# A change to a kernel

A Trainium2 kernel in raw Bass. Each change is traced through the code before it is run; then its result is given, and at the end why.

## The inputs

From the reference program:

~~~python
kernel_name = 'mk_macaron_d1_jaxref_r8_f1ea65'
~~~

The reference program's inputs, by name, type and shape:

~~~text
L0_attn_x: float32 [16, 512, 128]
L0_attn_w_q: float32 [128, 1024]
L0_attn_w_k: float32 [128, 1024]
L0_attn_w_v: float32 [128, 1024]
L0_attn_w_proj: float32 [1024, 128]
L0_attn_b_proj: float32 [128]
L0_attn_ln_gamma: float32 [128]
L0_attn_ln_beta: float32 [128]
L0_ffn_w_gate: float32 [352, 128]
L0_ffn_w_up: float32 [352, 128]
L0_ffn_w_down: float32 [128, 352]
~~~

## The kernel

This version passes the check below. Parts that the changes do not touch are left out, as marked.

~~~python
from contextlib import ExitStack
import concourse.bass as bass
from concourse import mybir
F32 = mybir.dt.float32
F32R = mybir.dt.float32r
ALU = mybir.AluOpType
ACT = mybir.ActivationFunctionType
AX = mybir.AxisListType
B, S, D = 16, 512, 128
NH, HD = 16, 64
PAIRS = NH // 2
NP = B * PAIRS
FF = 352
T = S // 128
# ... lines 15 to 17 left out
FP = 384
# ... lines 19 to 23 left out
class Mem:
    def __init__(self, nc, ctx):
        self.nc, self.ctx = nc, ctx
    def sb(self, name, shape, dt=F32):
        return self.ctx.enter_context(self.nc.sbuf_tensor(name, shape, dt))
    def ps(self, name, shape):
        return self.ctx.enter_context(self.nc.psum_tensor(name, shape, F32))
    def sem(self, name):
        return self.ctx.enter_context(self.nc.semaphore(name))
# ... lines 33 to 36 left out
def there(n, count):
    return not isinstance(n, int) or 0 <= n < count
def wait(eng, sem, count):
    if not isinstance(count, int) or count > 0:
        eng.wait_ge(sem, count)
class Norms:
# ... lines 43 to 55 left out
    def stats_of(self, nc, src, k, i):
        for t in range(T):
            ins = nc.vector.bn_stats(self.stats[i][:, k * T + t, :], src[:, t * D:(t + 1) * D])
        ins.then_inc(self.st, 1)
    def moments(self, nc, dve, c, groups, i, slots, eps):
# ... lines 61 to 65 left out
        v.tensor_tensor(mv[:, 2, :], stats[:, :, 2], stats[:, :, 5], ALU.add).then_inc(self.mom, 1)
        dve.wait_ge(self.mom, 3 * c + 1)
        v.tensor_scalar(self.mean[i][:, b], mv[:, 0, :], 0.5, None, ALU.mult)
        v.tensor_tensor(mv[:, 1, :], mv[:, 1, :], mv[:, 1, :], ALU.mult).then_inc(self.mom, 1)
        dve.wait_ge(self.mom, 3 * c + 2)
        v.scalar_tensor_tensor(mv[:, 2, :], mv[:, 1, :], D / 4.0, mv[:, 2, :], ALU.mult, ALU.add).then_inc(self.mom, 1)
        dve.wait_ge(self.mom, 3 * c + 3)
        for k in slots:
            ins = v.tensor_scalar(self.var[i][:, k * T:k * T + T], self.mv[i][:, 2, k * T:k * T + T],
                                  1.0 / D, eps[k], ALU.mult, ALU.add)
        ins.then_inc(self.ve, 1)
# ... lines 77 to 80 left out
    def shift(self, nc, dve, c, i, slots):
        b = slice(slots[0] * T, slots[-1] * T + T)
        dve.wait_ge(self.rs, c + 1)
        nc.vector.scalar_tensor_tensor(self.off[i][:, b], self.mean[i][:, b], -1.0, self.rstd[i][:, b],
                                       ALU.mult, ALU.mult).then_inc(self.sh, 1)
    def apply(self, nc, k, i, dst, src):
        for t in range(T):
            ins = nc.scalar.activation(dst[:, t * D:(t + 1) * D], src[:, t * D:(t + 1) * D], ACT.Identity,
                                       scale=self.rstd[i][:, k * T + t:k * T + t + 1],
                                       bias=self.off[i][:, k * T + t:k * T + t + 1])
        ins.then_inc(self.out[k], 1)
class Quant:
# ... lines 93 to 105 left out
    def maxima(self, nc, src, i):
        nc.vector.tensor_reduce(self.amax[i][:, 0:src.shape[1] // BLK], blocks(src), AX.X, ALU.max,
                                apply_absolute_value=True).then_inc(self.s_amax, 1)
    def scales(self, nc, dve, c, i, n):
        dve.wait_ge(self.s_amax, c + 1)
        nc.vector.tensor_scalar(self.scale[i][:, 0:n], self.amax[i][:, 0:n], -SIXTH, -1e-12, ALU.mult, ALU.min)
        nc.vector.tensor_scalar(self.scale_tie[i][:, 0:n], self.amax[i][:, 0:n], SIXTH_TIE, 1e-12,
                                ALU.mult, ALU.max).then_inc(self.s_scales, 1)
    def inverses(self, nc, dve, c, i, n):
        dve.wait_ge(self.s_scales, c + 1)
        nc.vector.reciprocal(self.inv[i][:, 0:n], self.scale_tie[i][:, 0:n]).then_inc(self.s_inv, 1)
    def divide(self, nc, pool, c, src, i, n):
        pool.wait_ge(self.s_inv, c + 1)
        nc.gpsimd.tensor_tensor(blocks(self.val[i][:, 0:n * BLK]), src, per_block(self.inv[i][:, 0:n], n),
                                ALU.mult).then_inc(self.scaled, 1)
# ... lines 121 to 124 left out
    def add(self, nc, dve, c, i, n):
        dve.wait_ge(self.s_magic, c + 1)
        nc.vector.scalar_tensor_tensor(self.val[i][:, 0:n * BLK], self.magic[i][:, 0:n * BLK], LEAST,
                                       self.val[i][:, 0:n * BLK], ALU.max, ALU.add).then_inc(self.added, 1)
    def subtract(self, nc, dve, c, i, n):
        dve.wait_ge(self.added, c + 1)
        nc.vector.scalar_tensor_tensor(self.val[i][:, 0:n * BLK], self.magic[i][:, 0:n * BLK], LEAST,
                                       self.val[i][:, 0:n * BLK], ALU.max, ALU.subtract).then_inc(self.grid, 1)
    def rescale(self, nc, pool, c, dst, i, n):
# ... lines 134 to 137 left out
        else:
            t = dst.shape[1]
            val = val.rearrange("p (t b i) -> p t b i", t=t, i=BLK)
            scale = scale.rearrange("p (t b i) -> p t b i", t=t, i=1).broadcast_to([128, t, n // t, BLK])
        nc.gpsimd.tensor_tensor(dst, val, scale, ALU.mult).then_inc(self.quant, 1)
def make_program(nc, x_in, w_q, w_k, w_v, w_proj, b_proj, gamma_in, beta_in, w_gate, w_up, w_down, out):
    v, a, g, pe_ = nc.vector, nc.scalar, nc.gpsimd, nc.tensor
    x_g = x_in.rearrange("b (t p) d -> b p t d", p=128)
    out_g = out.rearrange("b (t p) d -> b p t d", p=128)
    with ExitStack() as whole:
        mem = Mem(nc, whole)
        ident = mem.sb("ident", [128, 128])
        neg_half = mem.sb("neg_half", [128, 2 * T])
        gamma = mem.sb("gamma", [128, D])
        beta = mem.sb("beta", [128, D])
        bproj = mem.sb("bproj", [128, D])
        wguT = mem.sb("wguT", [128, 2, FP])
        wdT = mem.sb("wdT", [128, FT, D])
# ... lines 156 to 165 stand in the diff
        s_wraw = mem.sem("s_wraw")
        def ffn_block(last):
            tag = "L" if last else "F"
            LAG_N, LAG_A, LAG_H, LAG_B, LAG_C = (0, 1, 2, 3, 4) if last else (4, 0, 1, 2, 3)
            LOOP = range(3, B // 2)
            with ExitStack() as scope:
                m = Mem(nc, scope)
# ... lines 173 to 179 stand in the diff
                xqT = [m.sb(f"{tag}xqT{i}", [128, S]) for i in two]
                sg = [m.sb(f"{tag}sg{i}", [128, FF]) for i in two]
                h = [m.sb(f"{tag}h{i}", [128, T * FF]) for i in two]
                q = [m.sb(f"{tag}q{i}", [128, T, FP]) for i in two]
                hqT = [m.sb(f"{tag}hqT{i}", [128, FT, S]) for i in two]
                xout = [m.sb(f"{tag}xout{i}", [128, T * D]) for i in two]
                pT = m.ps(f"{tag}pT", [128, 512])
                pD = m.ps(f"{tag}pD", [128, 512])
                pGU = m.ps(f"{tag}pGU", [128, 2, 2, 512])
                pH = [m.ps(f"{tag}pH{i}", [128, 512]) for i in two]
# ... lines 190 to 192 left out
                EPS = (1e-5, 1e-6 if last else 1e-5)
# ... lines 194 to 215 left out
                W0 = 0 if last else 1
                NW = FT * FP
                def y_of(c):
                    return Y[:, bass.ds(c, 1), :].rearrange("p o n -> p (o n)")
                def tiles(ap):
                    return ap.rearrange("p (t d) -> p t d", t=T)
                def each_tile(ap):
                    return ap[:, :].rearrange("p (o d) -> p o d", o=1).broadcast_to([128, T, D])
                def steps(eng, step):
                    def body(j):
                        for par in two:
                            step(j, par)
                    for j in range(LOOP.start):
                        body(j)
                    with eng.Fori(LOOP.start, LOOP.stop) as j:
                        body(j)
                    for j in range(LOOP.stop, LOOP.stop + 2):
# ... lines 233 to 242 stand in the diff
                    @block.sync
                    def _(sp):
                        if not last:
                            wraw = h[1][:, 0:NW].rearrange("p (k f) -> p k f", k=3)
                            sp.wait_ge(s_pad, 1)
                            for k, w in enumerate((w_gate, w_up)):
                                sp.dma_start(wraw[:, k, 0:256].rearrange("p (t d) -> p t d", t=2),
                                             w[0:256, :].rearrange("(t p) d -> p t d", p=128)).then_inc(s_wraw, 16)
                                sp.dma_start(wraw[0:FF - 256, k, 256:384], w[256:FF, :]).then_inc(s_wraw, 16)
                            sp.dma_start(wraw[:, 2, 0:FF], w_down).then_inc(s_wraw, 16)
                            for i in two:
                                sp.dma_start(tiles(xin[i][:, :]), x_g[i]).then_inc(s_x[i], 16)
                            for dst, src in ((gamma, gamma_in), (beta, beta_in), (bproj, b_proj)):
                                sp.dma_start(dst[:, :], src.rearrange("(a d) -> a d", a=1).broadcast_to([128, D])).then_inc(s_const, 16)
                            for c in range(B):
                                sp.dma_start(tiles(Y[:, c, :]), x_g[c]).then_inc(s_xy, 16)
                            for k, w in enumerate((w_q, w_k, w_v)):
                                sp.dma_start(w_raw[:, k, :], w).then_inc(s_raw, 16)
                            sp.wait_ge(s_const, 48)
                            sp.wait_ge(s_xy, 16 * B)
                        else:
                            for i in two:
                                sp.dma_start(x1in[i][:, :], x1[i]).then_inc(s_x[i], 16)
                        def step(j, par):
                            c, i = stage(j, par, 0)
                            if there(c + 2, B) and there(c, B):
                                if last:
                                    sp.wait_ge(s_x2, c + 1)
                                    sp.dma_start(x1in[i][:, :], x1[bass.ds(c + 2, 1)].rearrange("o p n -> (o p) n")).then_inc(s_x[i], 16)
                                else:
                                    sp.wait_ge(norms.out[0], c + 1)
                                    sp.dma_start(tiles(xin[i][:, :]),
                                                 x_g[bass.ds(c + 2, 1)].rearrange("o p t d -> (o p) t d")).then_inc(s_x[i], 16)
                            c, i = stage(j, par, LAG_C)
                            if there(c, B):
                                sp.wait_ge(s_res, c + 1)
                                if last:
                                    sp.dma_start(out_g[bass.ds(c, 1)].rearrange("o p t d -> (o p) t d"),
                                                 tiles(xout[i][:, :])).then_inc(s_out[i], 16)
                                else:
                                    sp.dma_start(x1[bass.ds(c, 1)].rearrange("o p n -> (o p) n"),
# ... lines 284 to 289 left out
                        with sp.Fori(LOOP.start, LOOP.stop - 1) as j:
# ... lines 291 to 293 left out
                        for i in two:
                            sp.wait_ge(s_out[i], 16 * (B // 2))
                    @block.vector
                    def _(dve):
                        if not last:
                            dve.wait_ge(s_wraw, 80)
                            qh.maxima(nc, h[1][:, 0:NW], 1)
                            qh.scales(nc, dve, 0, 1, NW // BLK)
                            qh.inverses(nc, dve, 0, 1, NW // BLK)
                            qh.add(nc, dve, 0, 1, NW // BLK)
                            qh.subtract(nc, dve, 0, 1, NW // BLK)
                        else:
                            dve.wait_ge(s_const, 48)
                        def step(j, par):
                            (cN, iN), (cA, iA), (cH, iH), (cB, iB) = (
# ... lines 309 to 319 stand in the diff
                                    v.tensor_tensor(h[iH][:, t * FF:(t + 1) * FF], sg[t % 2][:, :],
                                                    pGU[:, t % 2, 1, 0:FF], ALU.mult).then_inc(s_h, 1)
                            if tB:
                                dve.wait_ge(s_h, 4 * cB + 4)
                                qh.maxima(nc, h[iB][:, :], iB)
                                qh.scales(nc, dve, cB + W0, iB, k)
                                qh.inverses(nc, dve, cB + W0, iB, k)
                            if tA:
                                if last:
# ... lines 329 to 332 left out
                            if tN:
                                if not last:
                                    dve.wait_ge(s_res, cN + 1)
                                norms.stats_of(nc, y_of(cN) if last else xout[iN][:, :], 1, par)
                            if tA or tN:
                                if isinstance(j, int):
                                    groups = sum(min(max(c + 1, 0), B) for c in (cA, cN))
# ... lines 340 to 343 left out
                            if tA or tN:
                                if not last:
                                    wait(dve, norms.out[1], min(cN - 1, B) if isinstance(cN, int) else cN - 1)
                                norms.shift(nc, dve, 2 * j + par, par, slots(tA, tN))
                            if tB:
                                qh.add(nc, dve, cB + W0, iB, k)
                            if tA:
                                dve.wait_ge(norms.out[0], cA + 1)
                                qx.maxima(nc, xn[iA][:, :], iA)
# ... lines 353 to 358 left out
                            if tN and last:
                                dve.wait_ge(norms.out[1], cN + 1)
                                v.tensor_tensor(tiles(xm[iN][:, :]), tiles(xm[iN][:, :]), each_tile(gamma),
                                                ALU.mult).then_inc(s_gam, 1)
# ... lines 363 to 366 left out
                            if tN and last:
                                dve.wait_ge(s_bet, cN + 1)
                                dve.wait_ge(s_x[iN], 16 * (j + 1))
                                v.tensor_tensor(xin[iN][:, :], xm[iN][:, :], x1in[iN][:, :], ALU.add).then_inc(s_x2, 1)
                        steps(dve, step)
                    @block.gpsimd
                    def _(pool):
                        if not last:
                            g.memset(h[1][:, :], 0.0).then_inc(s_pad, 1)
                            g.memset(ident[:, :], 0.0).then_inc(s_ident, 1)
# ... lines 377 to 386 left out
                        def step(j, par):
                            (cN, iN), (cA, iA), (cB, iB) = (stage(j, par, lag) for lag in (LAG_N, LAG_A, LAG_B))
                            tN, tA, tB = (there(c, B) for c in (cN, cA, cB))
# ... lines 390 to 395 left out
                            if tN and not last:
                                pool.wait_ge(norms.out[1], cN + 1)
                                g.tensor_tensor(tiles(y_of(cN)), tiles(xm[iN][:, :]), each_tile(bproj),
                                                ALU.add).then_inc(s_y, 1)
                            if tB:
                                qh.rescale(nc, pool, cB + W0, q[iB][:, :, 0:FF].rearrange("p t (b i) -> p t b i", i=BLK), iB, T * HB)
                            if tN and last:
                                pool.wait_ge(s_gam, cN + 1)
                                g.tensor_tensor(tiles(xm[iN][:, :]), tiles(xm[iN][:, :]), each_tile(beta),
                                                ALU.add).then_inc(s_bet, 1)
# ... lines 406 to 409 left out
                    def _(act):
                        if not last:
                            qh.magics(nc, act, 0, 1, NW // BLK)
                            for k in range(3):
                                act.wait_ge(s_wT_ps, k + 1)
                                src = (pT, pD, pH[0])[k]
                                dst = wguT[:, k, :] if k < 2 else wdT[:, :, :].rearrange("p t d -> p (t d)")
                                a.activation(dst, src[:, 0:FP], ACT.Copy, scale=1.0 if k < 2 else 0.5).then_inc(s_wT, 1)
                        def step(j, par):
# ... lines 419 to 429 stand in the diff
                                    wait(act, s_h, 4 * cH + t - 1)
                                    a.activation(sg[t % 2][:, :], pGU[:, t % 2, 0, 0:FF], ACT.Silu).then_inc(s_silu, 1)
                            def transposed(tt):
                                if tC:
                                    for t in tt:
                                        act.wait_ge(s_hqT_ps, 4 * cC + t + 1)
                                        a.activation(hqT[iC][:, :, t * 128:(t + 1) * 128],
                                                     pH[t % 2][:, 0:FP].rearrange("p (c k) -> p c k", c=FT),
                                                     ACT.Copy).then_inc(s_hqT, 1)
                            transposed(range(T))
                            if tH:
                                act.wait_ge(s_xqT_ps, cH + 1)
                                a.activation(xqT[iH][:, :], pT[:, :], ACT.Copy).then_inc(s_xqT, 1)
# ... lines 443 to 445 left out
                            if tA:
                                act.wait_ge(norms.sh, 2 * j + par + 1)
                                norms.apply(nc, 0, par, xn[iA][:, :], xin[iA][:, :])
                                if last:
                                    a.activation(y_of(cA), xin[iA][:, :], ACT.Copy).then_inc(s_x2y, 1)
                            silu(1)
                            if tN:
                                if not last:
                                    wait(act, s_y, cN - 1)
                                if not tA:
                                    act.wait_ge(norms.sh, 2 * j + par + 1)
                                norms.apply(nc, 1, par, xm[iN][:, :], y_of(cN) if last else xout[iN][:, :])
                            silu(2)
                            if tC:
                                act.wait_ge(s_down, cC + 1)
                                wait(act, s_out[iC], 16 * (j + (par - LAG_C - iC) // 2))
                                a.activation(xout[iC][:, :], pD[:, :], ACT.Copy).then_inc(s_res, 1)
# ... lines 463 to 465 left out
                            if tN and not last:
                                act.wait_ge(s_nT_ps, cN + 1)
                                a.activation(xhT[:, bass.ds(cN * S, S)], pT[:, :], ACT.Copy).then_inc(s_nT, 1)
                        steps(act, step)
                    @block.tensor
                    def _(pe):
                        def tr(dst, src):
                            return pe_.transpose(dst, src, ident[:, :])
                        if not last:
# ... lines 475 to 477 left out
                            for k in range(3):
                                dst = (pT, pD, pH[0])[k]
                                for c in range(FT):
                                    ins = tr(dst[:, c * 128:(c + 1) * 128], wq[:, k * FP + c * 128:k * FP + (c + 1) * 128])
                                ins.then_inc(s_wT_ps, 1)
                            pe.wait_ge(s_wT, 3)
                        def step(j, par):
                            (cN, iN), (cH, iH), (cC, iC) = (stage(j, par, lag) for lag in (LAG_N, LAG_H, LAG_C))
                            tN, tH, tC = (there(c, B) for c in (cN, cH, cC))
                            def gate_up(tt):
                                if tH:
                                    pe.wait_ge(s_xqT, cH + 1)
                                    for t in tt:
                                        wait(pe, s_h, 4 * cH + t - 1)
                                        for k in range(2):
                                            ins = pe_.matmul(pGU[:, t % 2, k, 0:FF], xqT[iH][:, t * 128:(t + 1) * 128],
                                                             wguT[:, k, 0:FF], start=True, stop=True)
                                        ins.then_inc(s_gu, 1)
                            if tC:
                                pe.wait_ge(qh.quant, cC + W0 + 1)
                                for t in range(T):
                                    wait(pe, s_hqT, 4 * cC + t - 1)
                                    for c in range(FT):
                                        ins = tr(pH[t % 2][:, c * 128:(c + 1) * 128], q[iC][:, t, c * 128:(c + 1) * 128])
                                    ins.then_inc(s_hqT_ps, 1)
                            if tH:
                                pe.wait_ge(qx.quant, cH + 1)
                                wait(pe, s_xqT, cH)
                                if not last:
                                    wait(pe, s_nT, cH + LAG_H - LAG_N)
                                for t in range(T):
                                    ins = tr(pT[:, t * 128:(t + 1) * 128], xq[iH][:, t * 128:(t + 1) * 128])
                                ins.then_inc(s_xqT_ps, 1)
                            gate_up((0, 1))
                            if tC:
                                if last:
                                    pe.wait_ge(s_x2y, cC + 1)
                                elif isinstance(cC, int) and cC == 0:
                                    pe.wait_ge(s_xy, 16 * B)
                                wait(pe, s_res, cC)
                                pe_.matmul(pD[:, :], ident[:, :], y_of(cC), start=True, stop=False)
                                for t in range(T):
                                    pe.wait_ge(s_hqT, 4 * cC + t + 1)
                                    for c in range(FT):
                                        ins = pe_.matmul(pD[:, t * 128:(t + 1) * 128], hqT[iC][:, c, t * 128:(t + 1) * 128],
                                                         wdT[:, c, :], start=False, stop=t == T - 1 and c == FT - 1)
                                ins.then_inc(s_down, 1)
                            gate_up((2, 3))
                            if tN and not last:
                                pe.wait_ge(norms.out[1], cN + 1)
                                pe.wait_ge(s_xqT, min(cH + 1, B) if isinstance(cH, int) else cH + 1)
                                for t in range(T):
                                    ins = tr(pT[:, t * 128:(t + 1) * 128], xm[iN][:, t * 128:(t + 1) * 128])
# ... lines 531 to 539 stand in the diff
    ROUNDS = KT * (NP // GP)
    SCALE = float(HD) ** -0.5
    def half(hd):
        return slice(64 * hd, 64 * hd + 64)
    def steps(eng, body):
        for p in (6, 7):
            body(-1, p, 1)
        for p in range(PAIRS):
            body(0, p, 0)
        with eng.Fori(0, B // 2 - 1) as c:
            for bpar in (1, 0):
                for p in range(PAIRS):
                    body(2 * c + 2 - bpar, p, bpar)
        for p in range(PAIRS):
            body(B - 1, p, 1)
        for p in range(3):
            body(B, p, 0)
    def rounds_at(i):
        if not isinstance(i, int):
# ... lines 559 to 562 left out
    def round_place(p, bpar, r):
        k = r if isinstance(r, int) and r < 4 else p + 4
        return k % 4, (k // 4) % 2, (bpar if k < 8 else 1 - bpar) if k >= 4 else 0
    with ExitStack() as scope:
        m = Mem(nc, scope)
        wp = m.sb("wp", [128, PAIRS, D])
# ... lines 569 to 576 stand in the diff
        KL = [m.sb(f"KL{i}", [128, S], F32R) for i in range(4)]
        SH = [m.sb(f"SH{i}", [128, S], F32R) for i in range(2)]
        VA = [m.sb(f"VA{i}", [128, KT, S]) for i in range(2)]
        E = [[m.sb(f"E{kt}{hd}", [128, S]) for hd in range(2)] for kt in range(KT)]
        ES = [[m.sb(f"ES{i}{hd}", [128, S]) for hd in range(2)] for i in range(2)]
        OT = [m.sb(f"OT{i}", [128, S]) for i in range(4)]
        ON = m.sb("ON", [128, S])
        LROW = m.sb("LROW", [128, S])
        LC = [m.sb(f"LC{i}", [128, 2, 4]) for i in range(2)]
# ... lines 586 to 604 stand in the diff
        s_qhi = m.sem("s_qhi")
        s_khi = m.sem("s_khi")
        s_va = m.sem("s_va")
        s_qlo = m.sem("s_qlo")
# ... lines 609 to 615 stand in the diff
        s_add = m.sem("s_add")
        s_pv = m.sem("s_pv")
        s_ot = m.sem("s_ot")
        s_l = m.sem("s_l")
        s_lrow = m.sem("s_lrow")
        s_lc = m.sem("s_lc")
        s_rec = m.sem("s_rec")
        s_rhi = m.sem("s_rhi")
        s_rlo = m.sem("s_rlo")
        s_rrow = m.sem("s_rrow")
        s_rb = m.sem("s_rb")
        s_norm = m.sem("s_norm")
        s_proj = m.sem("s_proj")
        s_yout = m.sem("s_yout")
        def batch(b):
            return Y[:, bass.ds(b, 1), :].rearrange("p o n -> p (o n)")
        with nc.Block() as block:
# ... lines 633 to 640 stand in the diff
                    if there(i - 2, NP):
                        sp.wait_ge(s_rlo, i - 1)
                        for hl in range(2):
# ... lines 644 to 696 stand in the diff
                def body(b, p, bpar):
                    i = PAIRS * b + p
                    for s in range(KT):
                        if there(i, NP):
                            act.wait_ge(s_scores, 4 * i + s + 1)
                            for hd in range(2):
                                if hd == 0:
                                    wait(act, s_pv, 4 * i - 3 + s)
                                wait(act, s_add, 6 * i - 5 + hd + 2 * max(s - 1, 0))
                                a.activation(E[s][hd][:, :], pS[hd][:, :], ACT.Exp).then_inc(s_exp, 1)
                        if s == 0 and there(i - 1, NP):
                            act.wait_ge(s_pv, 4 * i)
                            wait(act, s_norm, i - 4)
                            a.activation(OT[(p - 1) % 4][:, :], pO[:, :], ACT.Copy).then_inc(s_ot, 1)
                        if s == 0 and there(i + 2, NP):
                            act.wait_ge(s_q, i + 3)
                            a.activation(QH[(p + 2) % 4][:, :], pM[:, :], ACT.Copy, scale=SCALE).then_inc(s_qhi, 1)
                        if s == 1 and there(i + 2, NP):
                            act.wait_ge(s_k, i + 3)
                            a.activation(KH[(p + 2) % 4][:, :], pM[:, :], ACT.Copy).then_inc(s_khi, 1)
# ... lines 717 to 726 stand in the diff
                                act.wait_ge(s_v, r + 1)
                                a.activation(VA[of][:, kt, :], pM[:, :], ACT.Copy).then_inc(s_va, 1)
                steps(act, body)
            @block.vector
            def _(dve):
# ... lines 732 to 797 stand in the diff
                        for hd in range(2):
                            lhs = kk[half(hd), :] if n == 3 else kk[half(hd), cols]
                            ins = pe_.matmul(pS[hd][:, :], lhs, qq[half(hd), :], start=n == 0, stop=n == 3)
                    ins.then_inc(s_scores, 1)
                def for_maxima(x, px, t):
                    if there(x, NP):
                        if t == 0:
                            pe.wait_ge(s_khi, x + 1)
# ... lines 806 to 812 stand in the diff
                    if there(i, NP):
                        of, j = (p // GP) % 2, p % GP
                        if j == 0:
                            pe.wait_ge(s_va, i + kt + 1)
                        if kt == 0:
                            wait(pe, s_ot, i)
                        if not there(i + 1, NP):
                            pe.wait_ge(s_exp, 8 * i + 2 * kt + 2)
                        for hd in range(2):
                            ins = pe_.matmul(pO[half(hd), :], VA[of][:, kt, j * 128 + 64 * hd:j * 128 + 64 * hd + 64],
                                             E[kt][hd][:, :], start=kt == 0, stop=kt == KT - 1)
# ... lines 824 to 833 stand in the diff
                    i = PAIRS * b + p
                    if po == 0:
                        wait(pe, s_yout, bo)
                        pe_.matmul(pY[:, :], ident[:, :], batch(bo), start=True, stop=False)
                    pe.wait_ge(s_norm, i - 2)
                    for t in range(T):
                        for n in range(2):
                            ins = pe_.matmul(pY[half(n), t * 128:(t + 1) * 128],
# ... lines 842 to 898 stand in the diff
def kernel(**inputs):
    import numpy as _np
    import concourse.bacc as _bacc
    from concourse import mybir as _mybir
    from concourse.bass_utils import run_bass_kernel_spmd as _run
    nc = _bacc.Bacc("TRN2", target_bir_lowering=False, num_devices=1)
# ... lines 905 to 909 left out
    args.append(nc.dram_tensor("out_0", (B, S, D), _mybir.dt.float32, kind="ExternalOutput").ap())
# ... lines 911 to 913 left out
~~~

## The check

Each version is built for the chip and then run in the instruction-level simulator with its race detector on. The run must end, and the outputs must be finite and agree with the reference within bounds. A version can fail by a data race, a semaphore race, a deadlock, NaN or inf, wrong values, a read of memory that it has not written, or a refusal by the build. The simulator fills memory that was never written with NaN and refuses most reads of bytes that still belong to an earlier tile.

## Change 1, to the kernel above

~~~diff
--- before.py
+++ after.py
@@ -156,10 +156,7 @@
         x1 = nc.dram_tensor("x1", (B, 128, T * D), F32, kind="Internal").ap()
         Y = mem.sb("Y", [128, B, T * D])
         xhT = mem.sb("xhT", [128, B * S])
-        wqk = mem.sb("wqk", [128, PAIRS, 2, 2, 128], F32R)
-        wv = mem.sb("wv", [128, 2, NH * HD], F32R)
-        s_whi = mem.sem("s_whi")
-        s_wlo = mem.sem("s_wlo")
+        w_raw = mem.sb("w_raw", [128, 3, NH * HD])
         s_raw = mem.sem("s_raw")
         s_ident = mem.sem("s_ident")
         s_const = mem.sem("s_const")
@@ -173,7 +170,6 @@
                 two = range(2)
                 xin = [m.sb(f"{tag}xin{i}", [128, T * D]) for i in two]
                 x1in = [m.sb(f"{tag}x1in{i}", [128, T * D]) for i in two] if last else None
-                w_raw = None if last else m.sb("w_raw", [128, 3, NH * HD])
                 xn = [m.sb(f"{tag}xn{i}", [128, T * D]) for i in two]
                 xm = [m.sb(f"{tag}xm{i}", [128, T * D]) for i in two]
                 xq = [m.sb(f"{tag}xq{i}", [128, T * D]) for i in two]
@@ -233,10 +229,6 @@
                         body(j)
                 def slots(tA, tN):
                     return [0] * tA + [1] * tN
-                def split_of(hl, k):
-                    if k < 2:
-                        return wqk[:, :, k, hl, :]
-                    return wv[:, hl, :].rearrange("p (j n) -> p j n", n=128)
                 def stage(j, par, lag):
                     return 2 * j + par - lag, (par - lag) % 2
                 with nc.Block() as block:
@@ -309,11 +301,6 @@
                                 stage(j, par, lag) for lag in (LAG_N, LAG_A, LAG_H, LAG_B))
                             tN, tA, tH, tB = (there(c, B) for c in (cN, cA, cH, cB))
                             k = T * HB
-                            if not last and isinstance(j, int) and 2 <= 2 * j + par < 5:
-                                kw = 2 * j + par - 2
-                                dve.wait_ge(s_whi, kw + 1)
-                                v.tensor_tensor(split_of(1, kw), w_raw[:, kw, :].rearrange("p (j n) -> p j n", n=128),
-                                                split_of(0, kw).bitcast(F32), ALU.subtract).then_inc(s_wlo, 1)
                             def hidden(t):
                                 if tH:
                                     dve.wait_ge(s_silu, 4 * cH + t + 1)
@@ -419,11 +406,6 @@
                             (cN, iN), (cA, iA), (cH, iH), (cB, iB), (cC, iC) = (
                                 stage(j, par, lag) for lag in (LAG_N, LAG_A, LAG_H, LAG_B, LAG_C))
                             tN, tA, tH, tB, tC = (there(c, B) for c in (cN, cA, cH, cB, cC))
-                            if not last and isinstance(j, int) and 2 <= 2 * j + par < 5:
-                                kw = 2 * j + par - 2
-                                act.wait_ge(s_raw, 48)
-                                a.activation(split_of(0, kw), w_raw[:, kw, :].rearrange("p (j n) -> p j n", n=128),
-                                             ACT.Copy).then_inc(s_whi, 1)
                             def silu(t):
                                 if tH:
                                     act.wait_ge(s_gu, 4 * cH + t + 1)
@@ -531,9 +513,9 @@
                                 ins.then_inc(s_nT_ps, 1)
                         steps(pe, step)
         ffn_block(False)
-        attention(nc, wqk, wv, w_proj, ident, xhT, Y)
+        attention(nc, w_raw, s_raw, w_proj, ident, xhT, Y)
         ffn_block(True)
-def attention(nc, wqk, wv, w_proj, ident, xhT, Y):
+def attention(nc, w_raw, s_raw, w_proj, ident, xhT, Y):
     v, a, g, pe_ = nc.vector, nc.scalar, nc.gpsimd, nc.tensor
     KT = S // 128
     GP = 4
@@ -569,8 +551,7 @@
         ones = m.sb("ones", [128, 128])
         onesr = m.sb("onesr", [128, 128], F32R)
         sel = m.sb("sel", [128, 128], F32R)
-        mask = m.sb("mask", [128, KT])
-        xc = [m.sb(f"xc{i}", [128, 2, S], F32R) for i in range(2)]
+        xf = [m.sb(f"xf{i}", [128, S]) for i in range(2)]
         QH = [m.sb(f"QH{i}", [128, S], F32R) for i in range(4)]
         QL = [m.sb(f"QL{i}", [128, S], F32R) for i in range(4)]
         KH = [m.sb(f"KH{i}", [128, S], F32R) for i in range(4)]
@@ -586,19 +567,17 @@
         REC = [m.sb(f"REC{i}", [128, 2, 4]) for i in range(2)]
         RC = [m.sb(f"RC{i}", [128, 2, 2, 4], F32R) for i in range(2)]
         RROW = m.sb("RROW", [128, S], F32R)
-        nmax = m.sb("nmax", [128, 128])
+        nmax = [m.sb(f"nmax{i}", [128, 2, KT], F32R) for i in range(2)]
         pS = [m.ps(f"pS{i}", [128, S]) for i in range(2)]
         pX = [m.ps(f"pX{i}", [128, S]) for i in range(2)]
         pO = m.ps("pO", [128, S])
         pM = m.ps("pM", [128, S])
         pY = m.ps("pY", [128, S])
-        pR = m.ps("pR", [128, S])
         s_wp = m.sem("s_wp")
         s_one = m.sem("s_one")
         s_zero = m.sem("s_zero")
         s_ones = m.sem("s_ones")
-        s_xhi = m.sem("s_xhi")
-        s_xc = m.sem("s_xc")
+        s_xf = m.sem("s_xf")
         s_q = m.sem("s_q")
         s_k = m.sem("s_k")
         s_v = m.sem("s_v")
@@ -609,7 +588,6 @@
         s_klo = m.sem("s_klo")
         s_xs = m.sem("s_xs")
         s_max = m.sem("s_max")
-        s_mrow = m.sem("s_mrow")
         s_sh = m.sem("s_sh")
         s_scores = m.sem("s_scores")
         s_exp = m.sem("s_exp")
@@ -633,8 +611,9 @@
             @block.sync
             def _(sp):
                 sp.dma_start(wp[:, :, :], w_proj.rearrange("(j p) d -> p j d", p=128)).then_inc(s_wp, 16)
+                sp.dma_start(xf[0][:, :], xhT[:, 0:S]).then_inc(s_xf, 16)
                 sp.wait_ge(s_wp, 16)
-                sp.wait_ge(s_ones, 5)
+                sp.wait_ge(s_ones, 4)
                 def body(b, p, bpar):
                     i = PAIRS * b + p
                     old, new = p % 2, 1 - p % 2
@@ -644,53 +623,43 @@
                             for hd in range(2):
                                 sp.dma_start(RROW[2 * hl + hd:2 * hl + hd + 1, :].bitcast(F32),
                                              RC[old][:, hl, hd, :].bitcast(F32)).then_inc(s_rrow, 16)
+                    if there(i + 1, NP):
+                        sp.wait_ge(s_max, 8 * (i + 2))
+                        for hd in range(2):
+                            sp.dma_start(SH[new][64 * hd:64 * hd + 1, :].bitcast(F32),
+                                         nmax[new][:, hd, :].bitcast(F32)).then_inc(s_sh, 16)
                     if there(i - 1, NP):
                         sp.wait_ge(s_lrow, i)
                         for hd in range(2):
                             sp.dma_start(LC[new][:, hd, :], LROW[64 * hd:64 * hd + 1, :]).then_inc(s_lc, 16)
+                    if p == 1 and there(b + 1, B) and there(b, B):
+                        sp.dma_start(xf[1 - bpar][:, :], xhT[:, bass.ds((b + 1) * S, S)]).then_inc(s_xf, 16)
                 steps(sp, body)
             @block.gpsimd
             def _(pool):
                 g.memset(ones[:, :], 1.0).then_inc(s_one, 1)
                 pool.wait_ge(s_one, 1)
-                def cols(b):
-                    return xhT[:, b * S:(b + 1) * S] if isinstance(b, int) else xhT[:, bass.ds(b * S, S)]
-                def split_hi(b, i):
-                    g.tensor_tensor(xc[i][:, 0, :], cols(b), ones[:, 0:1].broadcast_to([128, S]), ALU.mult).then_inc(s_xhi, 1)
-                def split_lo(b, i):
-                    g.tensor_tensor(xc[i][:, 1, :], cols(b), xc[i][:, 0, :].bitcast(F32), ALU.subtract).then_inc(s_xc, 1)
-                split_hi(0, 0)
-                pool.wait_ge(s_xhi, 1)
-                split_lo(0, 0)
                 def body(b, p, bpar):
                     i = PAIRS * b + p
                     par = p % 2
-                    for s in range(KT):
-                        if s == 0 and p == 1 and there(b + 1, B) and there(b, B):
-                            wait(pool, s_va, i + 3)
-                        if s == 2 and p == 1 and there(b + 1, B) and there(b, B):
-                            pool.wait_ge(s_xhi, b + 2)
-                        if s == 2 and there(i - 2, NP):
-                            pool.wait_ge(s_rec, i - 1)
-                            g.tensor_tensor(RC[par][:, 0, :, :], REC[par][:, :, :],
-                                            ones[:, 0:8].rearrange("p (h t) -> p h t", h=2), ALU.mult).then_inc(s_rhi, 1)
-                            pool.wait_ge(s_rhi, i - 1)
-                            g.tensor_tensor(RC[par][:, 1, :, :], REC[par][:, :, :], RC[par][:, 0, :, :].bitcast(F32),
-                                            ALU.subtract).then_inc(s_rlo, 1)
+                    if there(i - 2, NP):
+                        pool.wait_ge(s_rec, i - 1)
+                        g.tensor_tensor(RC[par][:, 0, :, :], REC[par][:, :, :],
+                                        ones[:, 0:8].rearrange("p (h t) -> p h t", h=2), ALU.mult).then_inc(s_rhi, 1)
+                        pool.wait_ge(s_rhi, i - 1)
+                        g.tensor_tensor(RC[par][:, 1, :, :], REC[par][:, :, :], RC[par][:, 0, :, :].bitcast(F32),
+                                        ALU.subtract).then_inc(s_rlo, 1)
+                    for s in range(1, KT):
                         if s == 1 and there(i, NP):
                             pool.wait_ge(s_exp, 8 * i + 4)
                             wait(pool, s_l, i - 1)
                             for hd in range(2):
                                 g.tensor_tensor(ES[par][hd][:, :], E[0][hd][:, :], E[1][hd][:, :], ALU.add).then_inc(s_add, 1)
-                        if s in (2, 3) and there(i, NP):
+                        if s > 1 and there(i, NP):
                             pool.wait_ge(s_exp, 8 * i + 2 * s + 2)
                             for hd in range(2):
                                 pool.wait_ge(s_add, 6 * i + 2 * s - 3 + hd)
                                 g.tensor_tensor(ES[par][hd][:, :], ES[par][hd][:, :], E[s][hd][:, :], ALU.add).then_inc(s_add, 1)
-                        if s == 1 and p == 1 and there(b + 1, B) and there(b, B):
-                            split_hi(b + 1, 1 - bpar)
-                        if s == 2 and p == 1 and there(b + 1, B) and there(b, B):
-                            split_lo(b + 1, 1 - bpar)
                 steps(pool, body)
             @block.scalar
             def _(act):
@@ -717,10 +686,10 @@
                         if s == 2 and p == 2 and (not isinstance(b, int) or b > 0):
                             act.wait_ge(s_proj, PAIRS * b)
                             a.activation(batch(b - 1), pY[:, :], ACT.Copy).then_inc(s_yout, 1)
-                        if s == 3 and there(i - 1, NP):
+                        if s == 2 and there(i - 1, NP):
                             act.wait_ge(s_l, i)
                             wait(act, s_lc, 32 * (i - 1))
-                            a.activation(LROW[0:65, :], pR[0:65, :], ACT.Copy).then_inc(s_lrow, 1)
+                            a.activation(LROW[0:65, :], pM[0:65, :], ACT.Copy).then_inc(s_lrow, 1)
                         if s == 3:
                             for r in rounds_at(i):
                                 kt, of, _ = round_place(p, bpar, r)
@@ -732,66 +701,59 @@
                 for i in range(2):
                     v.memset(SH[i][:, :].bitcast(F32), 0.0)
                 v.memset(RROW[:, :].bitcast(F32), 0.0)
-                v.memset(nmax[:, :], 0.0)
                 v.memset(onesr[:, :].bitcast(F32), 1.0).then_inc(s_ones, 1)
                 v.memset(sel[:, :].bitcast(F32), 0.0).then_inc(s_zero, 1)
-                v.tensor_tensor(mask[:, :], ident[:, 0:KT], ident[:, 64:64 + KT], ALU.add).then_inc(s_ones, 1)
                 dve.wait_ge(s_zero, 1)
                 for hd in range(2):
                     v.tensor_tensor(sel[0:4, half(hd)], ident[0:4, hd:hd + 1].broadcast_to([4, 64]),
                                     ident[0:4, 2 + hd:3 + hd].broadcast_to([4, 64]), ALU.add).then_inc(s_ones, 1)
-                dve.wait_ge(s_ones, 4)
+                dve.wait_ge(s_ones, 3)
                 v.memset(LROW[:, :], 1.0).then_inc(s_ones, 1)
-                def maxima(x, t):
+                def maxima(x, px, t):
                     if there(x, NP):
                         dve.wait_ge(s_xs, 4 * x + t + 1)
                         if t == 0:
-                            wait(dve, s_mrow, x)
+                            wait(dve, s_sh, 32 * (x - 1))
                         for hd in range(2):
-                            v.tensor_reduce(nmax[:, 64 * hd + t:64 * hd + t + 1], pX[hd][:, :], AX.X, ALU.max,
+                            v.tensor_reduce(nmax[px % 2][:, hd, t:t + 1], pX[hd][:, :], AX.X, ALU.max,
                                             negate=True).then_inc(s_max, 1)
                 def body(b, p, bpar):
                     i = PAIRS * b + p
                     par = p % 2
                     for s in range(KT):
+                        if s == 0 and there(i - 2, NP):
+                            dve.wait_ge(s_lc, 32 * (i - 1))
+                            v.reciprocal(REC[par][:, :, :], LC[par][:, :, :]).then_inc(s_rec, 1)
+                        if s == 3 and there(i - 2, NP):
+                            dve.wait_ge(s_rb, i - 1)
+                            wait(dve, s_proj, i - 2)
+                            v.tensor_tensor(ON[:, :], OT[(p - 2) % 4][:, :], pM[:, :], ALU.mult).then_inc(s_norm, 1)
                         if s < 2:
-                            maxima(i + 1, s + 2)
+                            maxima(i + 1, p + 1, s + 2)
                         else:
-                            maxima(i + 2, s - 2)
+                            maxima(i + 2, p, s - 2)
                         if s == 0 and there(i + 2, NP):
                             dve.wait_ge(s_qhi, i + 3)
                             v.scalar_tensor_tensor(QL[(p + 2) % 4][:, :], pM[:, :], SCALE, QH[(p + 2) % 4][:, :].bitcast(F32),
                                                    ALU.mult, ALU.subtract).then_inc(s_qlo, 1)
-                        if s == 1 and there(i - 3, NP):
-                            dve.wait_ge(s_rb, i - 2)
-                            wait(dve, s_proj, i - 3)
-                            v.tensor_tensor(ON[:, :], OT[(p - 3) % 4][:, :], pR[:, :], ALU.mult).then_inc(s_norm, 1)
-                        if s == 1 and there(i - 2, NP):
-                            dve.wait_ge(s_lc, 32 * (i - 1))
-                            v.reciprocal(REC[par][:, :, :], LC[par][:, :, :]).then_inc(s_rec, 1)
                         if s == 1 and there(i + 2, NP):
                             dve.wait_ge(s_khi, i + 3)
                             v.scalar_tensor_tensor(KL[(p + 2) % 4][:, :], pM[:, :], 1.0, KH[(p + 2) % 4][:, :].bitcast(F32),
                                                    ALU.mult, ALU.subtract).then_inc(s_klo, 1)
-                        if s == 2 and there(i + 1, NP):
-                            dve.wait_ge(s_mrow, i + 2)
-                            v.tensor_tensor(SH[1 - par][0:68, :].rearrange("p (t q) -> p t q", t=KT),
-                                            pR[0:68, 0:128].rearrange("p (o q) -> p o q", o=1).broadcast_to([68, KT, 128]),
-                                            mask[0:68, :].rearrange("p (t o) -> p t o", o=1).broadcast_to([68, KT, 128]),
-                                            ALU.mult).then_inc(s_sh, 1)
                 steps(dve, body)
             @block.tensor
             def _(pe):
-                def split_product(out, w, x):
-                    for n, (k, l) in enumerate(((0, 0), (0, 1), (1, 0))):
-                        ins = pe_.matmul(out, w[k], x[l], start=n == 0, stop=n == 2)
+                def per_head(k, p, x):
+                    for hd in range(2):
+                        ins = pe_.matmul(pM[half(hd), :], w_raw[:, k, p * 128 + 64 * hd:p * 128 + 64 * hd + 64], x,
+                                         start=True, stop=True)
                     return ins
                 def scores(i, p, kt):
                     cols = slice(kt * 128, kt * 128 + 128)
                     if kt == 0:
                         pe.wait_ge(s_qlo, i + 1)
                         pe.wait_ge(s_klo, i + 1)
-                        pe.wait_ge(s_sh, i + 1)
+                        pe.wait_ge(s_sh, 32 * (i + 1))
                     wait(pe, s_exp, 8 * i + 2 * kt)
                     f = p % 4
                     for n, (kk, qq) in enumerate(((KH[f], QH[f]), (KH[f], QL[f]), (KL[f], QH[f]), (onesr, SH[p % 2]))):
@@ -806,7 +768,7 @@
                         wait(pe, s_max, 8 * x + 2 * t)
                         f = px % 4
                         for hd in range(2):
-                            ins = pe_.matmul(pX[hd][:, :], QH[f][half(hd), t * 128:t * 128 + 128], KH[f][half(hd), :],
+                            ins = pe_.matmul(pX[hd][:, :], QH[f][half(hd), :].rearrange("p (q t) -> p t q", t=KT)[:, t, :], KH[f][half(hd), :],
                                              start=True, stop=True)
                         ins.then_inc(s_xs, 1)
                 def times_v(i, p, kt):
@@ -824,10 +786,9 @@
                         ins.then_inc(s_pv, 1)
                 def row_sums(i, par):
                     pe.wait_ge(s_add, 6 * i + 6)
-                    if there(i + 2, NP):
-                        pe.wait_ge(s_sh, i + 3)
+                    pe.wait_ge(s_klo, min(i + 4, NP) if isinstance(i, int) else i + 4)
                     for hd in range(2):
-                        ins = pe_.matmul(pR[half(hd), :], ones[:, 0:64], ES[par][hd][:, :], start=True, stop=True)
+                        ins = pe_.matmul(pM[half(hd), :], ones[:, 0:64], ES[par][hd][:, :], start=True, stop=True)
                     ins.then_inc(s_l, 1)
                 def project(b, p):
                     bo, po = (b, p - 3) if p >= 3 else (b - 1, p - 3 + PAIRS)
@@ -842,57 +803,54 @@
                                              ON[:, t * 128 + 64 * n:t * 128 + 64 * n + 64], wp[:, po, :],
                                              start=False, stop=po == PAIRS - 1 and t == T - 1)
                     ins.then_inc(s_proj, 1)
-                pe.wait_ge(s_ones, 5)
+                pe.wait_ge(s_ones, 4)
                 pe.wait_ge(s_one, 1)
                 pe.wait_ge(s_wp, 16)
+                pe.wait_ge(s_raw, 48)
                 def body(b, p, bpar):
                     i = PAIRS * b + p
-                    pb = bpar if p + 2 < PAIRS else 1 - bpar
-                    xs = [xc[pb][:, k, :] for k in range(2)]
+                    x = xf[bpar if p + 2 < PAIRS else 1 - bpar][:, :]
                     p2 = (p + 2) % PAIRS
                     for s in range(KT):
                         if there(i, NP):
                             scores(i, p, s)
+                        if s == 3 and there(i - 2, NP):
+                            pe.wait_ge(s_rrow, 64 * (i - 1))
+                            pe.wait_ge(s_lrow, min(i, NP) if isinstance(i, int) else i)
+                            pe_.matmul(pM[:, :], sel[0:64, :], RROW[0:64, :], start=True, stop=True).then_inc(s_rb, 1)
                         if s < 2:
                             for_maxima(i + 1, p + 1, s + 2)
                         else:
                             for_maxima(i + 2, p + 2, s - 2)
-                        if s == 1 and there(i - 3, NP):
-                            pe.wait_ge(s_rrow, 64 * (i - 2))
-                            pe.wait_ge(s_lrow, min(i - 1, NP) if isinstance(i, int) else i - 1)
-                            pe_.matmul(pR[:, :], sel[0:64, :], RROW[0:64, :], start=True, stop=True).then_inc(s_rb, 1)
                         if s == 0:
                             times_v(i - 1, (p - 1) % PAIRS, KT - 1)
                         else:
                             times_v(i, p, s - 1)
-                        if s == 3 and there(i - 1, NP):
-                            row_sums(i - 1, 1 - p % 2)
                         if s == 0 and there(i + 2, NP):
                             if p == 6:
-                                pe.wait_ge(s_xc, b + 2)
+                                pe.wait_ge(s_xf, 16 * (b + 2))
                             wait(pe, s_va, i + 4 if not isinstance(i, int) else min(i + 4, ROUNDS) if i >= 0 else (0, 2)[i + 2])
-                            split_product(pM[:, :], [wqk[:, p2, 0, k, :] for k in range(2)], xs).then_inc(s_q, 1)
+                            per_head(0, p2, x).then_inc(s_q, 1)
                         if s == 1 and there(i + 2, NP):
                             pe.wait_ge(s_qlo, i + 3)
-                            split_product(pM[:, :], [wqk[:, p2, 1, k, :] for k in range(2)], xs).then_inc(s_k, 1)
-                        if s == 2 and there(i + 1, NP):
-                            pe.wait_ge(s_max, 8 * (i + 2))
-                            if there(i - 3, NP):
-                                pe.wait_ge(s_norm, i - 2)
-                            for hd in range(2):
-                                ins = pe_.matmul(pR[half(hd), 0:128], nmax[:, half(hd)], ident[:, :], start=True, stop=True)
-                            ins.then_inc(s_mrow, 1)
-                        if s == 2 and there(i - 3, NP):
+                            per_head(1, p2, x).then_inc(s_k, 1)
+                        if s == 1 and there(i - 3, NP):
                             project(b, p)
+                        if s == 2 and there(i - 1, NP):
+                            row_sums(i - 1, 1 - p % 2)
                         if s == 3:
                             for r in rounds_at(i):
                                 kt, of, xb = round_place(p, bpar, r)
                                 pe.wait_ge(s_klo, i + 3 if not isinstance(i, int) else min(i + 3, NP))
                                 wait(pe, s_va, r)
+                                if there(i - 2, NP):
+                                    pe.wait_ge(s_norm, i - 1)
                                 if p == 4:
-                                    pe.wait_ge(s_xc, b + 2)
-                                split_product(pM[:, :], [xc[xb][:, k, kt * 128:(kt + 1) * 128] for k in range(2)],
-                                              [wv[:, k, of * S:of * S + S] for k in range(2)]).then_inc(s_v, 1)
+                                    pe.wait_ge(s_xf, 16 * (b + 2))
+                                for n in range(2):
+                                    ins = pe_.matmul(pM[half(n), :], xf[xb][:, kt * 128 + 64 * n:kt * 128 + 64 * n + 64],
+                                                     w_raw[:, 2, of * S:of * S + S], start=True, stop=True)
+                                ins.then_inc(s_v, 1)
                 steps(pe, body)
 _INS = ["L0_attn_x", "L0_attn_w_q", "L0_attn_w_k", "L0_attn_w_v", "L0_attn_w_proj", "L0_attn_b_proj",
         "L0_attn_ln_gamma", "L0_attn_ln_beta", "L0_ffn_w_gate", "L0_ffn_w_up", "L0_ffn_w_down"]
~~~

### Trace

1. The hunks, in order.
 - Whole scope: `wqk`, `wv`, `s_whi`, `s_wlo` go; `w_raw` [128,3,1024] F32 moves there from the first FFN scope. The two splitting blocks on `dve` and `act` go, with `split_of`.
 - `attention` receives `w_raw`, `s_raw`.
 - Attention tiles: `mask` and `xc` go, `xf` (2 × [128,512] F32) arrives, `nmax` becomes two F32R [128,2,4] tiles, and bank `pR` goes. Semaphores `s_xhi`, `s_xc`, `s_mrow` go; `s_xf` arrives.
 - sync: loads of `xf`, and two DMAs per pair from `nmax` to rows 0 and 64 of `SH`. `s_sh` now counts 32 per pair.
 - gpsimd: x splitting goes; the `RC` split moves to the body's start.
 - scalar: `LROW` is copied from `pM` at s==2.
 - vector: `s_ones` totals 4, the `SH` product goes, the reciprocal moves to s==0, and the norm of i-2 runs at s==3 from `pM`.
 - tensor: fp32 projections from `w_raw`/`xf`, strided `QH` stationary operand, row sums and reciprocal broadcast into `pM`.

2. Space. The whole scope loses 24576 B per partition and gains 12288 B. The first FFN scope loses its own 12288 B. Attention's `xc` 8192 B becomes `xf` 4096 B, and `nmax` shrinks from 512 B to 64 B. PSUM falls from 8 banks to 7. Nothing grows.

3. Who writes `w_raw` before its first read? sync issues three loads with `s_raw` in the first block, total 48. The removed act wait was the old guard. `pe.wait_ge(s_raw, 48)` now precedes every matmul on it, and only tensor reads it. The tile and semaphore outlive both blocks. Closed.

4. Setup counts. `onesr` gives `s_ones` 1, the two `sel` writes give 3, `dve.wait_ge(s_ones, 3)` agrees, and `LROW` gives 4. sync and tensor wait for 4. The `SH` zeros precede the `onesr` memset on the same queue and its increment, so the DMAs into `SH` come later.

5. Is the query order right? `nmax[new][:, hd, :]` is [128,4], flattened as 4q+t into a 512-element row. The stationary operand `rearrange("p (q t) -> p t q")[:, t, :]` puts query 4q+t on output partition q. These agree. Within `SH[half(hd)]` only row 0 or 64 is nonzero, and the `onesr` product adds exactly that row. Parities: `maxima(i+1, p+1)` and `maxima(i+2, p)` write the slot of x%2, the DMA reads `new` = (i+1)%2, and `scores` reads `SH[p % 2]`. `nmax` is F32R, so the copied bits are already in that format.

6. Can increments of different pairs meet one `s_sh` wait? The DMAs of x are issued after `s_max` 8(x+1). That needs `for_maxima(x, ..., 3)` in body x-1, s=1. In tensor order this follows `scores(x-1, ., 0)`, which waited `s_sh` 32x, the full count of pair x-1. For x=1: maxima t=2,3 follow scores(0,0), which waits 32. So the pairs never overlap in flight. Reuse of `nmax` at x waits 32(x-1), which covers x-2; x=2 waits 32, while x=0,1 skip. Reuse of `SH` for x needs tensor at body x-1, s=1, past scores(x-2). The Trainium skill's TensorE page says MATMULs complete in program order, so those reads have finished.

7. `xf`. Batch 0 gives 16; batch b+1 is loaded at p==1 and gives 16(b+2). Tensor waits that at p==4 for the first V round of the next batch, and at p==6 for its first Q. Prologue p=6, b=-1 waits 16, with bpar=1 selecting `xf[0]`. Overwriting `xf[1-bpar]` at body 8b+1: the last reader of batch b-1 is the K product at body 8b-3, and sync has just waited `s_max` 8(8b+3), well past it. A second load is issued eight bodies later, after tensor waited on the first. For b=15, `there(b + 1, B)` is false, and 16 loads serve 16 batches.

8. `pM` is now shared by five products. Steady body i:
 - s0, Q of i+2 waits `s_va` i+4, so the previous V is copied.
 - s1, K waits `s_qlo` i+3, which itself follows `s_qhi`.
 - s2, `row_sums(i-1)` waits `s_klo` i+3.
 - s3, the broadcast waits `s_lrow` i, the copy of those sums.
 - s3, V waits `s_norm` i-1, the read of the broadcast.
 Each overwrite follows the preceding reader.

9. What about the tail, where V rounds end? `ROUNDS` is 128. `round_place` gives k=p+4 and the Q wait gives count i+4, so the last round falls in body 123 (`rounds_at` itself is partly left out). Body 124 leaves broadcast 122 in `pM` with no V wait, and body 125 writes Q with only `s_va` 128. Is norm 122 finished? Before Q, `for_maxima(126, ., 2)` waits `s_max` 1012. That includes maxima(126,1), issued by vector at body 124 s=3 after the norm. The PSUM page describes strict FIFO, and the VectorE page a pipeline flush between operations; the norm also writes `ON` before the later reduce. Ordered.
 Body 126 writes row sums over broadcast 123: `for_maxima(127, ., 2)` waits 1020, again after that norm. Body 127 has no maxima left, but `project` at s==1 waits `s_norm` 125, the norm of 124, before row sums 126. Body 128 waits 126 the same way. Body 129 has no row sums; its broadcast 127 follows `project` with `s_norm` 127. Closed.

10. Deadlock from the tighter loop? In body i the broadcast needs `s_rrow` 64(i-1): sync's first item, then pool's first item, then vector's first item, then `s_lc` 32(i-1) from sync body i-1, then `s_lrow` i-1 at act body i-1 s=2, then tensor body i-1 s=2. This runs backwards in time. `s_lrow` i needs `s_l` i, posted at tensor s=2, with act's exp(i,2) ahead of it. Row sums need `s_add` 6i from pool body i-1, hence exp(i-1,3). The norm needs `s_rb` i-1, which tensor posts before `for_maxima(i+2,.,1)`, while vector does the norm before the matching maxima. V needs that norm, and nothing before the norm needs V of body i. The maxima(i+2,0) wait 32(i+1) is served by sync body i-1. No cycle.

11. Other reuse. `RROW` for i-2 is rewritten after `s_rlo` i-1, which follows the reciprocal in body i, after the norm of i-3, which waited `s_rb` i-2. The four `s_rrow` DMAs of a pair therefore never mix with the next pair's. `LC[new]` is rewritten after `s_rlo` i-1, past its reciprocal. `LROW` is rewritten after `s_lc` 32(i-1). `ON` is rewritten after `s_proj` i-2, which covers i-3. `OT` is rewritten after `s_norm` i-4, which covers i-5.

12. Legality. `w_raw` and `xf` are both F32; outputs are 64 partitions by 512 columns, one bank, at starts 0 and 64, each with `start=True` and no pending group in that bank. pool touches no PSUM. Vector's norm has only one PSUM input. The strided F32R stationary operand and the F32R output of a max reduce are the less usual operands; the PSUM page warns of noncontiguous speed in PSUM only, and the Trainium skill does not say either is refused. Rounding the shift affects numerator and denominator of the softmax alike, since both use the same E.

13. The forecast is a pass. The riskiest access is the Q write into `pM` at body 125, closed by `wait(pe, s_max, 8 * x + 2 * t)` together with vector's norm preceding that reduce. Residual risk lies in the builder's view of the F32R reduce and strided operand.

Verdict before the run: it passes the check (chance of passing: 84 in 100).

### Result

The version failed with a data race.

~~~text
PsumBankConflict: PSUM bank conflict (core 0): Activation READ(pM) and the earlier PE WRITE(pM) both use PSUM bank 5, partitions 0-31, and nothing orders them: the earlier instruction is PE instruction #800 and engine Activation is only synchronized with PE instructions through #787.
Prior Instruction I-6172 :  PE Matmult wait:S[s_va]>=5 out=[dt.float32@pM_set:[[512, 64], [1, 512]]] in=[dt.float32@w_raw_set+2560:[[3072, 128], [1, 512]], dt.float32@xf0_set+128:[[512, 128], [1, 64]]] start_tensor_calc=True stop_tensor_calc=True tile_size=(128, 64) tile_position=(0, 0) 
Current Instruction I-3337 : ACT Activation wait:S[s_l]>=1 out=[dt.float32@LROW_set:[[512, 65], [1, 512]]] in=[dt.float32@pM_set:[[512, 65], [1, 512]], 0, 1, 0] func=ActivationFunctionType.Copy  update:S[s_lrow]++1
~~~

## Trying a fix

The ACT read is the `LROW` copy of pair 0, waiting `s_l` 1. The PE write is the first half of V round 5: `xf0` offset 128 gives kt 1, `w_raw` offset 2560 gives of 1, and by `round_place` body 1. After `row_sums(0, .)` ends at #787, tensor issues eight score matmuls, two for maxima and two for `times_v`; #800 is V. Moving the sums from `pR` into `pM` set this off. Later bodies place the broadcast between, with its `s_lrow` wait, and V waits `s_norm`. In body 1 `there(i - 2, NP)` is false, so V waits only `s_klo` and `s_va`. Step 8 traced the steady body only. V needs `s_lrow` 1 there. Body 0 has no sums, and later sums are followed by a guarded broadcast, so V alone needs the wait.

~~~diff
--- before.py
+++ after.py
@@ -846,4 +846,6 @@
                                 if there(i - 2, NP):
                                     pe.wait_ge(s_norm, i - 1)
+                                elif there(i - 1, NP):
+                                    pe.wait_ge(s_lrow, i)
                                 if p == 4:
                                     pe.wait_ge(s_xf, 16 * (b + 2))
~~~

The new branch runs only at `i` 1 and makes V round 5 follow the scalar read of the sums. That copy needs `s_l` 1 and exponentials whose scores tensor has already posted, so no cycle appears. No space is added, and the next `s_lrow` increment needs later tensor work. The remaining risk is a fault hidden behind this early one, most likely in the tail, where the norm's read before the Q write of body 125 is ordered only through a later reduce. Chance of passing: 86 in 100.

The patched version passed the check.

The pass confirms that the V write of body 1 now follows the scalar read; the patched version was not run on a chip. The patch cures the fault. The added wait acts on one body only, and the rest of the change stays. Placing round 5 in body 1 leaned on `rounds_at`, partly left out; the message's `S[s_va]>=5`, its operands and its instruction numbers agree with that placing. By the same trace a separate `if there(i - 1, NP):` in place of the `elif` would also serve; that form was not run.

## Why change 1 failed

The rule, from the check's message, is that two engines on one bank and the same partitions must be ordered. The Trainium skill's PSUM page puts it per bank and quadrant. Before the change the row sums lay in `pR`, a bank that no V round wrote, so V needed only the waits for the readers of `pM`.

A chip could be harmed, depending on timing: that page says that accesses which meet in this way raise an error and that the reader mostly gets wrong data, and a V product that lands before the read replaces the sums.

The trace in hindsight. Step 8 holds for the steady body that it names, and fails as an account of all bodies. It set out "Steady body i" and closed with "Each overwrite follows the preceding reader", taking "s3, the broadcast waits `s_lrow` i" and "s3, V waits `s_norm` i-1" as always present. Step 9 then ran only the tail.

No step ran body 1 by hand. There the row sums run under `there(i - 1, NP)`, while both later guards still fail, so i=1 is the one trip with row sums and no broadcast. A list of `pM`'s writers on that trip, each with its waits, would have shown V with none that the `LROW` copy posts.

Step 13 was wrong in its forecast of a pass and in naming the Q write of body 125 as the riskiest access; the V write of body 1 was the unordered one. The tail argument of step 9 holds on recount, and the patched version passed with no wait added there.

To carry over. When a change moves a product into a shared PSUM bank and the ordering wait sits under a `there(i - k, ...)` guard, list that bank's writers and readers for each trip, at the start or at the end, on which one guard is true and the other is false.
